# A change to a kernel

A Trainium2 kernel in raw Bass. Each change is traced through the code before it is run; then its result is given, and at the end why.

## The inputs

From the reference program:

~~~python
kernel_name = 'mk_gnn_ffn_d1_gnn_r32_635c2d'
~~~

The reference program's inputs, by name, type and shape:

~~~text
x: float32 [10000, 512]
src: int32 [5000]
dst: int32 [5000]
edge_type_2: int32 [5000]
L0_gnn_basis1: float32 [30, 512, 512]
L0_gnn_att1: float32 [2, 30]
L0_gnn_gate_w1: float32 [2, 512, 1]
L0_gnn_root1: float32 [512, 512]
L0_gnn_bias1: float32 [512]
L0_gnn_basis2: float32 [30, 512, 512]
L0_gnn_att2: float32 [2, 30]
L0_gnn_gate_w2: float32 [2, 512, 1]
L0_gnn_root2: float32 [512, 512]
L0_gnn_bias2: float32 [512]
L0_ffn_gate_w: float32 [8, 512]
L0_ffn_gate_b: float32 [8]
L0_ffn_sw1: float32 [2, 64, 512]
L0_ffn_sb1: float32 [2, 64]
L0_ffn_sw2: float32 [2, 512, 64]
L0_ffn_sb2: float32 [2, 512]
L0_ffn_rw1: float32 [8, 64, 512]
L0_ffn_rb1: float32 [8, 64]
L0_ffn_rw2: float32 [8, 512, 64]
L0_ffn_rb2: float32 [8, 512]
~~~

## The kernel

This version passes the check below. Parts that the changes do not touch are left out, as marked.

~~~python
from contextlib import ExitStack
import concourse.bass as bass
from concourse import mybir
F32 = mybir.dt.float32
F32R = mybir.dt.float32r
I32 = mybir.dt.int32
I16 = mybir.dt.int16
ALU = mybir.AluOpType
ACT = mybir.ActivationFunctionType
AX_X = mybir.AxisListType.X
P = 128
EPS = 1e-5
# ... lines 13 to 17 left out
    def times(self, a, b=0):
        c = a * self.k + b
        return c if self.i is None else self.i * (a * self.step) + c
# ... lines 21 to 23 left out
    def mod(self, n):
        assert self.step % n == 0
        return self.k % n
def wait(eng, sem, value):
    if not isinstance(value, int) or value > 0:
        eng.wait_ge(sem, value)
def gnn_moe_kernel(nc, x, src, dst, etype, basis, att, gate_w, root, bias,
                   moe_gate_wT, moe_gate_b, w1T, sb1, rb1, w2T, sb2, rb2, out):
    N, H = x.shape
    E = src.shape[0]
    KC = H // P
    QT = 4
    NB = basis[0].shape[0]
    R = att[0].shape[0]
    NE = rb1.shape[0]
    FH = w1T.shape[1]
    FC = FH // P
# ... lines 41 to 44 left out
    PW = 2 * P
# ... lines 46 to 49 left out
    ISUB = 120 // NB
# ... lines 51 to 70 left out
    w_dram = [nc.dram_tensor(f"w_dram{l}", (R * ISUB, P, H), F32, kind="Internal").ap() for l in range(2)]
    ctx = ExitStack()
    with ctx:
        base = nc.sbuf_base + (-nc.sbuf_base) % 64
        top = [base]
        def place(name, shape, dt=F32, at=None):
            size = 2 if dt == I16 else 4
            for n in shape[1:]:
                size *= n
            if at is None:
                at = top[0]
                top[0] = at + size + (-size) % 32
            return nc.alloc_sbuf_tensor_at(name, shape, dt, offset=at), at + size + (-size) % 32
        def sb(name, shape, dt=F32):
            return place(name, shape, dt)[0]
        ident = sb("ident", [P, P])
        ones_lower = sb("ones_lower", [P, PW])
        ones, lower = ones_lower[:, 0:P], ones_lower[:, P:PW]
        before = sb("before", [P, P])
# ... lines 90 to 103 left out
        mv = sb("mv", [P, 4, 2, 2])
        rstd = sb("rstd", [P, 4, 2])
        nmr = sb("nmr", [P, 4, 2])
        ebn = sb("ebn", [P, 4, 6])
        emv = sb("emv", [P, 4, 2])
        erstd = sb("erstd", [P, 4, 1])
        enmr = sb("enmr", [P, 4, 1])
        logit = sb("logit", [P, 4])
        gate = sb("gate", [P, 4])
        e_type = sb("e_type", [ER, EC], I32)
        e_src = sb("e_src", [ER, EC], I32)
        e_dst = sb("e_dst", [ER, EC], I32)
        e_rec = sb("e_rec", [ER, EC, 2], I32)
        e_zero = sb("e_zero", [ER, EC])
        e_scan = sb("e_scan", [ER, EC])
        e_f = sb("e_f", [ER, 4, EC])
        e_i = sb("e_i", [ER, 4, EC], I32)
        e_pos = sb("e_pos", [ER, EC], I32)
        e_iota = sb("e_iota", [ER, EC])
        n_col = sb("n_col", [P, 4], I32)
        minus_half = sb("minus_half", [P, 4])
        n_colf = sb("n_colf", [P, 4])
        t_iota = sb("t_iota", [P, NPAIR + 1])
        fill_rec = sb("fill_rec", [P, ET, 2], I32)
        zeros = sb("zeros", [P, H])
        gw = sb("gw", [P, KC, NE])
        gbias = sb("gbias", [P, NE])
        b1 = sb("b1", [P, FC])
        NR2 = NE + 2
        sel = sb("sel", [P, NE, 64], F32R)
        b2 = sb("b2", [P, H])
        b2lo = sb("b2lo", [P, H])
        b2r = sb("b2r", [P, H], F32R)
        lo_row = sb("lo_row", [P, 1])
        common = top[0]
        w1h, e1 = place("w1h", [P, KC, FH], F32R, at=common)
        w1l, e2 = place("w1l", [P, KC, FH], F32R, at=e1)
        w2l, e3 = place("w2l", [P, FC, H], F32R, at=e2)
        w2h, e4 = place("w2h", [P, FC, H], F32R, at=e3)
        stage_w1, _ = place("stage_w1", [P, KC, FH], at=e1)
        stage_w2, _ = place("stage_w2", [P, FC, H], at=e2)
        root1h, a1 = place("root1h", [P, KC, H], F32R, at=common)
        root1l, a2 = place("root1l", [P, KC, H], F32R, at=a1)
        basis_t, a3 = place("basis_t", [BP, 2, 4, H], at=a2)
        wevac, a4 = place("wevac", [P, 2, 2, H], at=a3)
        th_b, a5 = place("th_b", [P, 2, H], F32R, at=a3)
        tl_b, a6 = place("tl_b", [P, 2, H], F32R, at=a5)
        assert a6 <= a4 and e3 <= a3 <= e4
        late = max(e4, a4)
        top[0] = late
        root2h, root2l = sb("root2h", [P, KC, H], F32R), sb("root2l", [P, KC, H], F32R)
        root2_end = top[0]
        wrh, wrl = sb("wrh", [P, R * ISUB, H], F32R), sb("wrl", [P, R * ISUB, H], F32R)
        m_at = top[0]
        row_src = sb("row_src", [P, ET * P], I16)
        stage0, s1 = place("stage0", [P, KC, H], at=m_at)
        assert s1 <= top[0]
        late_out, _ = place("late_out", [P, 2, H], at=m_at)
        xy_at = top[0]
        xin = sb("xin", [P, 4, 2, H])
        yout_at = top[0]
        yout = sb("yout", [P, 2, 2, H])
        xn_at = top[0]
        xn_a = sb("xn_a", [P, 2, H])
        th_a, tl_a = sb("th", [P, 2, H], F32R), sb("tl", [P, 2, H], F32R)
        xe_at = top[0]
        gx = sb("gx", [P, 6, H])
        xn_e = sb("xn_e", [P, 4, H])
        eh_at = top[0]
        eh, el = sb("eh", [P, 2, H], F32R), sb("el", [P, 2, H], F32R)
        same_at = top[0]
        same = sb("same", [P, 2, 2, PW], F32R)
        msg = sb("msg", [P, 4, H])
        stage1, s2 = place("stage1", [P, KC, H], at=xe_at)
        assert s2 <= top[0]
        scratch_at = top[0]
        scratch = sb("scratch", [P, H])
        assert top[0] <= nc.sbuf_usable_end, (top[0], nc.sbuf_usable_end)
        th, tl = (th_a, th_b), (tl_a, tl_b)
        xr, f1 = place("xr", [P, 2, QT, H], at=xe_at)
        cwt, f2 = place("cwt", [P, 2, QT * P], F32R, at=f1)
        tn, f3 = place("tn", [P, QT, H], at=eh_at)
        zr, f4 = place("zr", [P, 4, QT, H], at=root2_end)
        tth, f5 = place("tth", [P, 2, KC, QT * P], F32R, at=late)
        ttl, f6 = place("ttl", [P, 2, KC, QT * P], F32R, at=xy_at)
        gel, f7 = place("gel", [P, 2, QT * P], at=yout_at)
        gsc, f8 = place("gsc", [P, 2, QT * P], at=f7)
        gth, f9 = place("gth", [P, FC, QT * P], F32R, at=m_at)
        gtl, f10 = place("gtl", [P, FC, QT * P], F32R, at=xn_at)
        lgt, f11 = place("lgt", [P, QT * P], at=f10)
        assert f2 <= eh_at and f3 <= same_at and f4 <= m_at and f5 <= root2_end
        assert f6 <= yout_at and f8 <= xn_at and f9 <= xy_at and f11 <= xe_at
        top[0] = same_at
        gwp = sb("gwp", [P, KC, P], F32R)
        lgs = sb("lgs", [P, QT, NE])
        qbn = sb("qbn", [P, 2, QT, 6])
        qmv = sb("qmv", [P, 2, QT, 2])
        qrstd = sb("qrstd", [P, 2, QT])
        qnmr = sb("qnmr", [P, 2, QT])
        lg = sb("lg", [P, QT, NE])
        lg2 = sb("lg2", [P, QT, NE])
        mx = sb("mx", [P, QT])
        ex = sb("ex", [P, QT, NE])
        sm = sb("sm", [P, QT])
        rc = sb("rc", [P, QT])
        pr = sb("pr", [P, QT, NE])
        mx8 = sb("mx8", [P, QT, 8])
        topv = sb("topv", [P, QT, 8])
# ... lines 212 to 222 stand in the diff
        s_small = sem("small_loaded")
        s_root = [sem("root1_loaded"), sem("root2_loaded")]
        s_pool = sem("pool_consts")
        s_const = sem("consts_made")
        s_apart = [sem("vector_waited"), sem("gpsimd_waited")]
        s_zero_rows = sem("trash_rows_zeroed")
        s_chain = sem("vector_chain")
        s_rooth = sem("root_hi")
        s_rootl = sem("root_lo")
        s_cnt = sem("relation_counted")
        s_pos = sem("positions_known")
        s_fill = sem("records_filled")
        s_rec = sem("record_scattered")
        s_recl = sem("records_loaded")
        s_slots = sem("slots_unpacked")
        s_turned = sem("src_slots_turned")
        s_row16 = sem("src_rows_evacuated")
        s_srow = sem("src_rows_stored")
        s_srcb = sem("src_rows_broadcast")
        s_same = sem("same_known")
        s_sidx = sem("scatter_rows_known")
        s_xin = [sem(f"tile_pair_loaded{i}") for i in range(4)]
        s_stat = sem("stats_known")
        s_norm = sem("tile_normalised")
        s_tp = sem("transposed")
        s_hi = sem("hi_written")
# ... lines 249 to 285 left out
        s_sm2 = sem("moe_small_loaded")
        s_qs = sem("moe_small_made")
# ... lines 288 to 297 left out
        s_bc = sem("weight_spread")
        s_gs = sem("weighted")
# ... lines 300 to 308 left out
        s_ct = sem("weights_ready")
        s_dn = sem("down_done")
        s_oe = sem("out_written")
# ... lines 312 to 406 left out
        def tiles_of(q):
            return QLAST if q.i is None and q.k == NQ - 1 else QT
# ... lines 409 to 412 left out
        def _(sp):
# ... lines 414 to 418 left out
            def load_basis(layer, c):
                rows = basis[layer].rearrange("b (s i) o -> (b s) i o", s=ISUB)
                sl = slice(4 * c.k, 4 * c.k + 4) if c.i is None else bass.ds(c.times(4), 4)
                cg = c + CS * layer
                for q in (slice(0, BMAIN), slice(BMAIN, BP)):
                    sp.dma_start(basis_t[q, cg.mod(2), :, :], rows[q, sl, :]).then_inc(s_bin[cg.mod(2)], 16)
            def store_w(layer, u):
                ug = u + CS // 2 * layer
                wait(sp, s_wv, ug.times(2, 2))
                rows = w_dram[layer].rearrange("m (u c j) o -> u j m c o", c=2, j=4)
                for j in range(4):
                    if u.i is None:
                        dst_rows = rows[u.k, j]
                    else:
                        dst_rows = rows[bass.ds(u.times(1), 1), j].rearrange("u m c o -> m (u c) o")
                    sp.dma_start(dst_rows, wevac[32 * j:32 * j + R * ISUB, ug.mod(2), :, :]).then_inc(s_wst[ug.mod(2)], 16)
            def step(st):
# ... lines 436 to 464 left out
                if st.t.i is None and st.t.k - chunk_end(st.layer) in (-3, 1):
# ... lines 466 to 470 left out
                    rows = slice(4 * first, 4 * last)
                    sp.dma_start(wrl[rows, :, :].bitcast(F32),
                                 w_dram[st.layer].rearrange("m i o -> i m o")[rows]).then_inc(s_wl, 16)
# ... lines 474 to 481 left out
            def zero_late_rows(layer):
                for table, r in zero_rows[layer]:
                    n = min(P, N + PW - r)
                    sp.dma_start(table[r:r + n, :], zeros[0:n, :]).then_inc(s_zero_rows, 16)
# ... lines 486 to 490 left out
                sp.dma_start(stage_w2[:], w2T.rearrange("(c p) d -> p c d", p=P)).then_inc(s_stw, 16)
            for t, a in ((e_type, etype), (e_src, src), (e_dst, dst)):
                sp.dma_start(t[:], a.rearrange("(p c) -> p c", p=ER)).then_inc(s_edges, 16)
            load_pair(SA, Pos(0))
            sp.dma_start(stage0[:], root[0].rearrange("(k p) o -> p k o", p=P)).then_inc(s_root[0], 16)
            for l in range(2):
                sp.dma_start(bias_b[l][:], bias[l].rearrange("(a d) -> a d", a=1).to_broadcast([P, H])).then_inc(s_small, 16)
                for s in range(R):
                    sp.dma_start(gatew[l][:, s, :], gate_w[l][s].rearrange("d a -> a d").to_broadcast([P, H])).then_inc(s_small, 16)
            for g in range(1, 4):
                load_pair(SA, Pos(g))
            for c in range(2):
                load_basis(0, Pos(c))
            sp.dma_start(stage1[:], root[1].rearrange("(k p) o -> p k o", p=P)).then_inc(s_root[1], 16)
            sp.wait_ge(s_const, 1)
            sp.dma_start(records.rearrange("(p t) c -> p t c", p=P), fill_rec[:]).then_inc(s_fill, 16)
            zero_late_rows(0)
            sp.dma_start(gw[:], moe_gate_wT.rearrange("(k p) e -> p k e", p=P)).then_inc(s_sm2, 16)
            sp.dma_start(gbias[:], moe_gate_b.rearrange("(a e) -> a e", a=1).to_broadcast([P, NE])).then_inc(s_sm2, 16)
            sp.dma_start(b1[:, 0:1], sb1.rearrange("n (f a) -> (n f) a", a=1)).then_inc(s_sm2, 16)
            for c in range(1, FC):
                sp.dma_start(b1[:, c:c + 1], rb1[2 * c - 2:2 * c, :].rearrange("e (f a) -> (e f) a", a=1)).then_inc(s_sm2, 16)
            for i in range(3):
                sp.dma_start(b2[i * NR2:i * NR2 + NE, :], rb2).then_inc(s_sm2, 16)
                sp.dma_start(b2[i * NR2 + NE:(i + 1) * NR2, :], sb2).then_inc(s_sm2, 16)
            walk(sp, SA, step)
            flush_stores(SA)
# ... lines 518 to 523 stand in the diff
            def q_rows(table, q):
                if q.i is None and q.k == NQ - 1:
                    return table[N - QLAST * P:N, :].rearrange("(p j) d -> p j d", j=QLAST)
                groups = table[0:QT * P * (NQ - 1), :].rearrange("(q p j) d -> q p j d", p=P, j=QT)
                if q.i is None:
                    return groups[q.k]
                return groups[bass.ds(q.times(1), 1)].rearrange("q p j d -> p (q j) d")
            def q_tiles(q):
                return QLAST if q.i is None and q.k == NQ - 1 else QT
            def load_group(q):
                if q.i is None and q.k >= NQ:
                    return
                load_z(q)
                load_x(q)
            def load_z(q):
                n = q_tiles(q)
                wait(sp, s_ost[q.mod(4)], q.div(4).times(16))
                sp.dma_start(zr[:, q.mod(4), 0:n, :], q_rows(z, q)).then_inc(s_zin[q.mod(4)], 16)
            def load_x(q):
                n = q_tiles(q)
                wait(sp, s_zx, q.times(1, -1))
                sp.dma_start(xr[:, q.mod(2), 0:n, :], q_rows(x, q)).then_inc(s_xr[q.mod(2)], 16)
            def store_group(q):
                n = q_tiles(q)
                wait(sp, s_oe, q.times(QT, n))
                if n != QT:
# ... lines 550 to 572 left out
        def _(pool):
            pool.memset(ident[:], 0.0).then_inc(s_pool, 1)
            pool.memset(ones[:], 1.0).then_inc(s_pool, 1)
            pool.memset(zeros[:], 0.0).then_inc(s_pool, 1)
# ... lines 577 to 583 left out
            pool.memset(lo_row[:], 1.0).then_inc(s_pool, 1)
            pool.memset(minus_half[:], -0.5)
            pool.memset(b2lo[:], 0.0).then_inc(s_pool, 1)
            pool.memset(b2[:], 0.0).then_inc(s_pool, 1)
            pool.wait_ge(s_pool, 10)
            pool.affine_select(out=ident[:], in_=ident[:], compare_op=ALU.not_equal, fill=1.0, base=0,
# ... lines 590 to 596 left out
            pool.affine_select(out=lo_row[:], in_=lo_row[:], compare_op=ALU.is_ge, fill=0.0, base=-NR2,
                               pattern=[[0, 1]], channel_multiplier=1).then_inc(s_pool, 1)
            pool.wait_ge(s_pool, 15)
            pool.affine_select(out=lo_row[:], in_=lo_row[:], compare_op=ALU.is_ge, fill=0.0, base=2 * NR2 - 1,
                               pattern=[[0, 1]], channel_multiplier=-1).then_inc(s_pool, 1)
            picks = b2lo[:, :].rearrange("p (e f) -> p e f", f=64)
            pool.affine_select(out=picks, in_=picks, compare_op=ALU.not_equal, fill=1.0, base=0,
                               pattern=[[-1, NE], [0, 64]], channel_multiplier=1).then_inc(s_pool, 1)
            pool.wait_ge(s_pool, 17)
            pool.affine_select(out=picks, in_=picks, compare_op=ALU.not_equal, fill=1.0, base=-2 * NR2,
                               pattern=[[-1, NE], [0, 64]], channel_multiplier=1).then_inc(s_pool, 1)
            pool.wait_ge(s_pool, 18)
            pool.tensor_copy(sel[:], picks).then_inc(s_pool, 1)
            pool.wait_ge(s_pool, 19)
            pool.sem_inc(s_const, 1)
            for l in range(2):
                for r in range(R):
                    pool.dma_start(att_c[:, l, r:r + 1],
                                   att[l][r].rearrange("(b a) -> b a", a=1).to_broadcast([NB, ISUB])
                                   .rearrange("b (s a) -> b s a", a=1)).then_inc(s_recl, 16)
            def rstd_of(r, m, mean, var, key, index, done):
# ... lines 618 to 622 left out
                for i in range(n):
                    ins = pool.tensor_scalar(m[:, i:i + 1], mean[:, i:i + 1], r[:, i:i + 1], -1.0, ALU.mult, ALU.mult)
                ins.then_inc(done, 1)
# ... lines 626 to 658 left out
            pool.dma_start(row_src[:],
                           src_rows.rearrange("(a t) p -> a (t p)", a=1).to_broadcast([P, ET * P])).then_inc(s_srcb, 16)
# ... lines 661 to 722 left out
            def add_late2(g):
                rows, k = late2_buffer(g)
                pool.wait_ge(s_y, NT + 2 * g + 2)
                pool.dma_start(pair_rows(z, Pos(g), 2), rows, accum_op=ALU.add).then_inc(s_late2[k], 16)
# ... lines 727 to 731 left out
            def group_rstd(q):
                s, n = q.mod(2), tiles_of(q)
# ... lines 734 to 736 left out
            def add_x(q):
                n = tiles_of(q)
# ... lines 739 to 755 left out
        def _(act):
            act.wait_ge(s_root[0], 16)
            act.activation(root1h[:], stage0[:], ACT.Copy).then_inc(s_rooth, 1)
# ... lines 759 to 767 left out
            def hi(st):
# ... lines 769 to 771 left out
                f = ACT.Relu if st.layer else ACT.Copy
                act.activation(th_a[:, s, :], tpb[s][:], f).then_inc(s_hi, 1)
            def edge_hi(pr):
                for b in range(2):
                    wait(act, s_tp, pr.T + b + 1)
                    wait(act, s_mm, pr.T - 2)
                    act.activation(th[pr.own][:, b, :], tpb[(pr.T + b) % 2][:], ACT.Copy).then_inc(s_hi, 1)
# ... lines 779 to 791 left out
            def edge_gated(pr):
# ... lines 793 to 798 left out
                for j in range(2):
                    act.activation(eh[:, j, :], xn_e[:, s + j, :], ACT.Copy, scale=gate[:, s + j:s + j + 1]).then_inc(s_eh, 1)
            def message(pr, j):
# ... lines 802 to 804 left out
                act.activation(msg[:, e % 4, :], outb[(pr.T + j) % 2][:], ACT.Copy).then_inc(s_msg, 1)
            def w_evac(c):
# ... lines 807 to 810 left out
                act.activation(wevac[:, u.mod(2), c.mod(2), :], wb[c.mod(2)][:], ACT.Copy).then_inc(s_wv, 1)
            def w_hi(layer, m):
                act.wait_ge(s_wl, 32 * (layer + 1))
                act.activation(wrh[:, m, :], wrl[:, m, :].bitcast(F32), ACT.Copy).then_inc(s_wh, 1)
            def expert_hi(n):
                act.wait_ge(s_stw, 32)
                o, i = (w1h, stage_w1) if n < FC else (w2h, stage_w2)
                m = slice(512 * (n % FC), 512 * (n % FC) + 512)
                o, i = (t[:].rearrange("p k f -> p (k f)")[:, m] for t in (o, i))
                act.activation(o, i, ACT.Copy).then_inc(s_ewh, 1)
# ... lines 821 to 834 left out
            def step(st):
# ... lines 836 to 846 left out
                if st.t.i is None:
                    if st.phase == SA and st.t.k == 1:
                        act.wait_ge(s_root[1], 16)
                        act.activation(root2h[:], stage1[:], ACT.Copy).then_inc(s_rooth, 1)
# ... lines 851 to 876 left out
            def q_norm(q):
                n = tiles_of(q)
# ... lines 879 to 884 left out
            def q_hi(q, k):
                n = tiles_of(q)
# ... lines 887 to 889 left out
                act.activation(tth[:, q.mod(2), k, 0:n * P], tpb[k % 2][:, 0:n * P], ACT.Copy).then_inc(s_qth, 1)
            def gelu(q, c):
                n = tiles_of(q) * P
                u = 5 * q.k + c
                wait(act, s_up, q.times(FC, c + 1))
                wait(act, s_gl, q.times(FC, c - 1))
                act.activation(gel[:, u % 2, 0:n], outb[u % 2][:, 0:n], ACT.Gelu,
                               bias=b1[:, c:c + 1]).then_inc(s_ge, 1)
            def g_hi(q, c):
                n = tiles_of(q) * P
                if c == 0:
                    wait(act, s_ge, q.times(FC, 1))
                    wait(act, s_dn, q.times(QT))
                    source = gel[:, (5 * q.k) % 2, 0:n]
                else:
                    wait(act, s_gs, q.times(NE // 2, c))
                    source = gsc[:, (c - 1) % 2, 0:n]
                act.activation(gth[:, c, 0:n], source, ACT.Copy).then_inc(s_gh, 1)
            def q_exp(q):
                n = tiles_of(q)
                wait(act, s_l2, q.times(1, 1))
                act.activation(ex[:, 0:n, :], lg2[:, 0:n, :], ACT.Exp).then_inc(s_ex, 1)
            def q_logits(q):
                n = tiles_of(q) * P
                wait(act, s_lg, q.times(1, 1))
                act.activation(lgt[:, 0:n], bank[7][:, 0:n], ACT.Copy).then_inc(s_lgt, 1)
# ... lines 916 to 922 stand in the diff
                    gelu(q, c)
                    if c == 0:
                        g_hi(q, c)
                    if c < KC and not missing(nxt):
                        q_hi(nxt, c)
                    if c:
                        g_hi(q, c)
                if not missing(nxt):
                    q_logits(nxt)
                if not missing(q + 2):
                    q_norm(q + 2)
                if not missing(nxt):
                    q_exp(nxt)
                    q_weights(nxt)
            for i in range(LATE2):
                if i + 1 < LATE2:
                    hi(late2_steps[i + 1])
                if i < FC:
                    expert_hi(FC + i)
            q_norm(Pos(0))
            late2_added(act)
            for k in range(KC):
                q_hi(Pos(0), k)
            q_logits(Pos(0))
            q_exp(Pos(0))
            q_norm(Pos(1))
# ... lines 949 to 951 left out
        def _(pe):
            def product(out_ap, hi_t, lo_t, hi_m, lo_m, ks, start=True, stop=True):
                ks = list(ks)
                for k in ks:
                    for a, b in ((hi_t, hi_m), (lo_t, hi_m), (hi_t, lo_m)):
                        first = start and k == ks[0] and a is hi_t and b is hi_m
                        last = stop and k == ks[-1] and b is lo_m
                        ins = pe.matmul(out_ap, a(k), b(k), start=first, stop=last)
                return ins
            pe.wait_ge(s_const, 1)
            pe.wait_ge(s_cnt, 1)
            pe.matmul(cnt[0:ER, 0:1], before[0:ER, 0:ER], e_scan[:, EC - 1:EC], start=True, stop=True)
            pe.matmul(cnt[:, 1:2], ones[0:ER, :], e_scan[:, EC - 1:EC], start=True, stop=True).then_inc(s_cnt, 1)
            def transpose(st):
                s = st.T.mod(2)
                wait(pe, s_lo, st.T.times(1, -1))
                if st.layer == 0:
                    wait(pe, s_norm, st.n.times(1, 1))
                    source = xn_a[:, st.t.mod(2), :]
                else:
                    if st.t.mod(2) == 0:
                        wait(pe, s_xin[st.gg.mod(4)], st.gg.div(4).times(16, 16))
                    source = xin[:, st.gg.mod(4), st.t.mod(2), :]
                for k in range(KC):
                    ins = pe.transpose(tpb[s][:, k * P:(k + 1) * P], source[:, k * P:(k + 1) * P], ident[:])
                ins.then_inc(s_tp, 1)
            def edge_turn(pr):
                wait(pe, s_same, 2 * pr.U + 2)
                wait(pe, s_el, pr.e + 2)
                for b in range(2):
                    wait(pe, s_lo, pr.T + b - 1)
                    for k in (2 * b, 2 * b + 1):
                        o = tpb[(pr.T + b) % 2][:, (k % 2) * PW:(k % 2 + 1) * PW]
                        for j in range(2):
                            m = same[:, pr.U % 2, j, :]
                            pe.matmul(o, eh[:, j, k * P:(k + 1) * P], m, start=j == 0, stop=False)
                            ins = pe.matmul(o, el[:, j, k * P:(k + 1) * P], m, start=False, stop=j == 1)
                    ins.then_inc(s_tp, 1)
# ... lines 990 to 1014 left out
            def w_rows(c, layer):
                wait(pe, s_bin[c.mod(2)], c.div(2).times(32, 32))
                wait(pe, s_wv, c.times(1, -1))
                for j in range(4):
                    ins = pe.matmul(wb[c.mod(2)][32 * j:32 * j + 32, :], att_block[layer][:], basis_t[:, c.mod(2), j, :],
                                    start=True, stop=True, tile_position=(0, 32 * j))
                ins.then_inc(s_w, 1)
            def step(st):
                a1 = later(st, 1)
                lead = lead_in(st)
                if st.phase == SA and st.t.i is None and st.t.k == TURN_AT:
                    pe.wait_ge(s_slots, 2)
                    pe.transpose(bank[7][0:ET, 0:P], src_slot[:], ident[:]).then_inc(s_turned, 1)
# ... lines 1028 to 1058 left out
                pair_step(SD, u)
            transpose(late2_steps[0])
            for st in late2_steps:
                if not is_tail(st):
                    transpose(Step(SE, st.t + 1))
                multiply(st)
            scattered(pe, 1)
            pe.wait_ge(s_y, 2 * NT)
            pe.wait_ge(s_ewl, 2 * FC)
            pe.wait_ge(s_qs, 1)
            def q_transpose(q, k):
                n = tiles_of(q)
                if k == 0:
                    wait(pe, s_qn, q.times(QT, n))
                wait(pe, s_qtl, q.times(KC, k - 1))
                if k < 2:
                    wait(pe, s_oe, q.times(QT, k - 1 - QT))
                for j in range(n):
                    ins = pe.transpose(tpb[k % 2][:, j * P:(j + 1) * P], tn[:, j, k * P:(k + 1) * P], ident[:])
                ins.then_inc(s_qtp, 1)
            def up(q, c):
                n = tiles_of(q) * P
                u = 5 * q.k + c
                if c == 0:
                    wait(pe, s_qtl, q.times(KC, KC))
                wait(pe, s_ge, q.times(FC, c - 1))
# ... lines 1085 to 1100 stand in the diff
                        ins = pe.matmul(bank[7][:, 0:n], gwp[:, k, :], t[:, s, k, 0:n],
                                        start=k + part == 0, stop=k + part == KC)
                ins.then_inc(s_lg, 1)
            def logits_by_token(q):
                wait(pe, s_lgt, q.times(1, 1))
                for j in range(tiles_of(q)):
                    ins = pe.transpose(bank[7][:, j * P:(j + 1) * P], lgt[:, j * P:(j + 1) * P], ident[:])
                ins.then_inc(s_lgx, 1)
# ... lines 1109 to 1121 stand in the diff
                    ins = product(o, lambda k: gth[:, k, j * P:(j + 1) * P], lambda k: gtl[:, k, j * P:(j + 1) * P],
                                  lambda k: w2h[:, k, :], lambda k: w2l[:, k, :], [c], start=False, stop=c == FC - 1)
                ins.then_inc(s_dn, 1)
            def group(q):
                nxt = q + 1
# ... lines 1127 to 1138 stand in the diff
                        logits_by_token(nxt)
                if not missing(nxt):
                    transpose_weights(nxt)
            for k in range(KC):
                q_transpose(Pos(0), k)
            logits(Pos(0))
            up(Pos(0), 0)
            logits_by_token(Pos(0))
            up(Pos(0), 1)
            transpose_weights(Pos(0))
            walk_groups(pe, group)
        @block.vector
        def _(dve):
            chained = [0]
            def link(ins):
                chained[0] += 1
                ins.then_inc(s_chain, 1)
                dve.wait_ge(s_chain, chained[0])
            dve.wait_ge(s_edges, 48)
            dve.wait_ge(s_const, 1)
            link(dve.tensor_scalar(e_zero[:], e_type[:], 0, None, ALU.is_equal))
            dve.tensor_tensor_scan(e_scan[:], ones[0:ER, 0:EC], e_zero[:], 0.0, ALU.mult, ALU.add).then_inc(s_cnt, 1)
            dve.tensor_copy(e_rec[:, :, 0], e_src[:])
            link(dve.tensor_copy(e_rec[:, :, 1], e_dst[:]))
            dve.wait_ge(s_cnt, 2)
            dve.tensor_copy(n_colf[0:ER, 0:1], cnt[0:ER, 0:1])
            link(dve.tensor_copy(n_colf[:, 1:2], cnt[:, 1:2]))
            link(dve.tensor_copy(n_col[:, 0:1], n_colf[:, 1:2]))
            link(dve.tensor_scalar(n_col[:, 1:2], n_col[:, 0:1], PW - 1, None, ALU.add))
            link(dve.tensor_scalar(n_col[:, 2:3], n_col[:, 1:2], 8, None, ALU.logical_shift_right))
            link(dve.tensor_copy(n_colf[:, 2:3], n_col[:, 2:3]))
            dve.tensor_scalar(rel[:], t_iota[:], n_colf[:, 2:3], None, ALU.is_ge)
            link(dve.tensor_scalar(n_colf[:, 3:4], n_colf[:, 2:3], float(PW), None, ALU.mult))
            link(dve.tensor_tensor(e_f[:, 0, :], e_scan[:], e_zero[:], ALU.subtract))
            link(dve.tensor_scalar(e_f[:, 0, :], e_f[:, 0, :], n_colf[0:ER, 0:1], None, ALU.add))
            link(dve.tensor_tensor(e_f[:, 1, :], e_iota[:], e_f[:, 0, :], ALU.subtract))
            link(dve.tensor_scalar(e_f[:, 1, :], e_f[:, 1, :], n_colf[0:ER, 3:4], None, ALU.add))
            link(dve.tensor_tensor(e_f[:, 2, :], e_f[:, 0, :], e_f[:, 1, :], ALU.subtract))
            link(dve.tensor_tensor(e_f[:, 2, :], e_f[:, 2, :], e_zero[:], ALU.mult))
            link(dve.tensor_tensor(e_i[:, 0, :], e_f[:, 2, :], e_f[:, 1, :], ALU.add))
            dve.tensor_scalar(e_i[:, 1, :], e_i[:, 0, :], P - 1, None, ALU.bitwise_and)
            link(dve.tensor_scalar(e_i[:, 2, :], e_i[:, 0, :], 7, None, ALU.logical_shift_right))
# ... lines 1181 to 1183 left out
            link(dve.tensor_reduce(sub_mask[:], ident[0:BP, 0:BP].rearrange("p (b s) -> p s b", s=ISUB), AX_X, ALU.add))
            for l in range(2):
                link(dve.memset(att_block[l][:], 0.0))
                for r in range(R):
                    ins = dve.tensor_scalar(att_block[l][:, r * ISUB:(r + 1) * ISUB], sub_mask[:], att_c[:, l, r:r + 1],
                                            None, ALU.mult)
                link(ins)
# ... lines 1191 to 1200 left out
            def lo(st):
                wait(dve, s_hi, st.T.times(1, 1))
                s = st.T.mod(2)
                if st.layer:
                    ins = dve.scalar_tensor_tensor(out=tl_a[:, s, :], in0=tpb[s][:], scalar=0.0, in1=th_a[:, s, :].bitcast(F32),
                                                   op0=ALU.max, op1=ALU.subtract)
                else:
                    ins = dve.tensor_tensor(tl_a[:, s, :], tpb[s][:], th_a[:, s, :].bitcast(F32), ALU.subtract)
                ins.then_inc(s_lo, 1)
            def edge_turned_lo(pr):
                for b in range(2):
                    wait(dve, s_hi, pr.T + b + 1)
                    dve.tensor_tensor(tl[pr.own][:, b, :], tpb[(pr.T + b) % 2][:], th[pr.own][:, b, :].bitcast(F32),
                                      ALU.subtract).then_inc(s_lo, 1)
# ... lines 1215 to 1232 left out
            def edge_stats(pr):
# ... lines 1234 to 1241 left out
                s = slice(pr.two, pr.two + 2)
                dve.wait_ge(s_eag, pr.e + 2)
                dve.tensor_scalar(erstd[:, s, 0], emv[:, s, 1], EPS, None, ALU.add).then_inc(s_ers, 1)
            def edge_shift(pr):
                s = slice(pr.two, pr.two + 2)
# ... lines 1247 to 1258 left out
            def edge_lo(pr):
                for j in range(2):
                    s = pr.two + j
                    dve.wait_ge(s_eh, pr.e + j + 1)
                    dve.scalar_tensor_tensor(out=el[:, j, :], in0=xn_e[:, s, :], scalar=gate[:, s:s + 1],
                                             in1=eh[:, j, :].bitcast(F32), op0=ALU.mult, op1=ALU.subtract).then_inc(s_el, 1)
            def edge_same(pr):
                if pr.U > 1:
                    dve.wait_ge(s_tp, pr.T - 2 if pr.u > 1 else (pr.u + 1) * 2 + B0 + ET - 4)
                rows = row_src[:, pr.u * PW:(pr.u + 1) * PW]
                for j in range(2):
                    t = 2 * pr.u + j
                    dve.tensor_scalar(same[:, pr.U % 2, j, :], rows, src_slot[:, t:t + 1], None,
                                      ALU.is_equal).then_inc(s_same, 1)
            def w_lo(layer, m):
                dve.wait_ge(s_wh, R * ISUB * layer + m + 1)
                dve.tensor_tensor(wrl[:, m, :], wrl[:, m, :].bitcast(F32), wrh[:, m, :].bitcast(F32),
                                  ALU.subtract).then_inc(s_wlo, 1)
            def expert_lo(n):
                dve.wait_ge(s_ewh, n + 1)
                o, i, h = (w1l, stage_w1, w1h) if n < FC else (w2l, stage_w2, w2h)
                m = slice(512 * (n % FC), 512 * (n % FC) + 512)
                o, i, h = (t[:].rearrange("p k f -> p (k f)")[:, m] for t in (o, i, h))
                dve.tensor_tensor(o, i, h.bitcast(F32), ALU.subtract).then_inc(s_ewl, 1)
# ... lines 1283 to 1290 left out
            def scatter_rows():
                dve.wait_ge(s_dup, ET)
                link(dve.tensor_scalar(keep[:], dups[:], 0.5, None, ALU.is_lt))
                link(dve.tensor_tensor(dups[:], src_slot[:], trash_f[:], ALU.subtract))
                link(dve.tensor_tensor(dups[:], dups[:], keep[:], ALU.mult))
# ... lines 1296 to 1315 left out
            def step(st):
# ... lines 1317 to 1328 left out
                if st.t.i is None:
                    if st.phase == SA and st.t.k == 1:
                        dve.wait_ge(s_rooth, 2)
                        dve.tensor_tensor(root2l[:], stage1[:], root2h[:].bitcast(F32), ALU.subtract).then_inc(s_rootl, 1)
                    if st.phase == SA and st.t.k == TURN_AT + 1:
                        dve.wait_ge(s_turned, 1)
                        dve.tensor_copy(src_row16[:], bank[7][0:ET, 0:P]).then_inc(s_row16, 1)
                    if st.phase == SA and st.t.k == REPEATS_AT:
                        dve.wait_ge(s_srcb, 16)
                    if st.phase == SA and REPEATS_AT <= st.t.k < REPEATS_AT + ET // 3:
                        find_repeats(3 * (st.t.k - REPEATS_AT), 3)
                    if st.phase == SA and st.t.k == REPEATS_AT + ET // 3:
                        scatter_rows()
                    if 0 <= st.t.k - W_SPLIT_AT[st.layer] < R * ISUB // 2:
                        for m in range(2):
                            w_lo(st.layer, 2 * (st.t.k - W_SPLIT_AT[st.layer]) + m)
                if lead:
                    pair_step(*lead)
            for t in range(2):
                pair_stats(Step(SA, Pos(t)))
            dve.wait_ge(s_rooth, 1)
            dve.tensor_tensor(root1l[:], stage0[:], root1h[:].bitcast(F32), ALU.subtract).then_inc(s_rootl, 1)
            for t in range(2, 4):
                pair_stats(Step(SA, Pos(t)))
            lo(Step(SA, Pos(0)))
            walk(dve, SA, step)
            for u in range(NPAIR):
                pair_step(SB, u)
            lo(late_steps[0])
            for st in late_steps:
                if not is_tail(st):
                    lo(Step(SL, st.t + 1))
                y_out(st)
            lo(Step(SC, Pos(0)))
            walk(dve, SC, step)
# ... lines 1364 to 1370 stand in the diff
                link(dve.scalar_tensor_tensor(out=b2r[:], in0=b2lo[:], scalar=lo_row[:, 0:1], in1=b2r[:].bitcast(F32),
                                              op0=ALU.mult, op1=ALU.add))
            def router_tiles():
                scattered(dve, 1)
# ... lines 1375 to 1387 stand in the diff
                for j in js:
                    if j == 0:
                        wait(dve, s_zx, q.times(1, 1))
                    dve.bn_stats(qbn[:, s, j, :], zr[:, q.mod(4), j, :]).then_inc(s_qbn, 1)
                if done:
                    n = tiles_of(q)
                    wait_apart(dve, s_qbn, q.times(QT, n))
                    for j in range(n):
                        dve.bn_aggr(qmv[:, s, j, :], qbn[:, s, j, :]).then_inc(s_qag, 1)
            def q_lo(q, k):
                n, s = tiles_of(q) * P, q.mod(2)
                wait(dve, s_qth, q.times(KC, k + 1))
                dve.tensor_tensor(ttl[:, s, k, 0:n], tpb[k % 2][:, 0:n], tth[:, s, k, 0:n].bitcast(F32),
                                  ALU.subtract).then_inc(s_qtl, 1)
# ... lines 1402 to 1409 stand in the diff
                wait(dve, s_gh, q.times(FC, c + 1))
                source = gel[:, (5 * q.k) % 2, 0:n] if c == 0 else gsc[:, (c - 1) % 2, 0:n]
                dve.tensor_tensor(gtl[:, c, 0:n], source, gth[:, c, 0:n].bitcast(F32), ALU.subtract).then_inc(s_gl, 1)
            def steps(q, total):
                done = [0]
                def chain(ins, last=False):
                    done[0] += 1
                    ins.then_inc(s_rt, 1)
                    wait_apart(dve, s_rt, q.times(total, done[0]))
                return chain, done
            ROUTER = 14
            def route_a(q, chain):
                n = tiles_of(q)
                wait(dve, s_lgx, q.times(1, 1))
                parts = bank[7][:, 0:n * P].rearrange("p (j k e) -> p j e k", k=P // NE, e=NE)[:, :, :, 0:2]
                chain(dve.tensor_reduce(lgs[:, 0:n, :], parts, AX_X, ALU.add))
                chain(dve.tensor_tensor(lg[:, 0:n, :], lgs[:, 0:n, :],
                                        gbias[:].rearrange("p (a e) -> p a e", a=1).to_broadcast([P, n, NE]), ALU.add))
                chain(dve.tensor_reduce(mx[:, 0:n], lg[:, 0:n, :], AX_X, ALU.max))
                wait(dve, s_ex, q.times(1))
                dve.tensor_tensor(lg2[:, 0:n, :], lg[:, 0:n, :],
                                  mx[:, 0:n].rearrange("p (j a) -> p j a", a=1).to_broadcast([P, n, NE]),
                                  ALU.subtract).then_inc(s_l2, 1)
            def route_b(q, chain):
                n = tiles_of(q)
                wait(dve, s_ex, q.times(1, 1))
                chain(dve.tensor_reduce(sm[:, 0:n], ex[:, 0:n, :], AX_X, ALU.add))
                chain(dve.reciprocal(rc[:, 0:n], sm[:, 0:n]))
                chain(dve.tensor_tensor(pr[:, 0:n, :], ex[:, 0:n, :],
                                        rc[:, 0:n].rearrange("p (j a) -> p j a", a=1).to_broadcast([P, n, NE]), ALU.mult))
                for j in range(n):
                    ins = dve.max(mx8[:, j, :], pr[:, j, :])
                chain(ins)
                chain(dve.tensor_copy(topv[:, 0:n, 0:2], mx8[:, 0:n, 0:2]))
                for j in range(n):
                    ins = dve.match_replace(rest[:, j, :], topv[:, j, :], pr[:, j, :], 0.0)
                chain(ins)
# ... lines 1447 to 1455 stand in the diff
                zt = zr[:, q.mod(4), j, :]
                dve.tensor_tensor(zt, downb[j][:], zt, ALU.add).then_inc(s_oe, 1)
            def group(q):
                nxt, nn = q + 1, q + 2
                for c in range(FC):
                    if c:
                        weigh(q, c)
                    else:
                        g_lo(q, c)
                    if c < KC and not missing(nxt):
                        q_lo(nxt, c)
                    if c:
                        g_lo(q, c)
                    if not missing(nn) and c < tiles_of(nn):
                        q_stats(nn, [c], c == tiles_of(nn) - 1)
                chain, _ = steps(nxt, ROUTER)
                if not missing(nxt):
                    route_a(nxt, chain)
                q_out(q, 0)
                if not missing(nxt):
                    route_b(nxt, chain)
                for j in range(1, tiles_of(q)):
                    q_out(q, j)
            def add_first():
                dve.wait_ge(s_xr[0], 16)
                dve.wait_ge(s_zin[0], 16)
                for j in range(QT):
                    ins = dve.tensor_tensor(zr[:, 0, j, :], zr[:, 0, j, :], xr[:, 0, j, :], ALU.add)
                ins.then_inc(s_zx, 1)
            lo(late2_steps[0])
            for i, st in enumerate(late2_steps):
# ... lines 1487 to 1489 left out
                if i < FC:
                    expert_lo(FC + i)
                elif i == FC:
                    bias_rows()
                elif i == FC + 1:
                    router_tiles()
                elif i == FC + 2:
                    add_first()
                elif i == FC + 3:
# ... lines 1499 to 1502 left out
            chain, _ = steps(Pos(0), ROUTER)
            route_a(Pos(0), chain)
            q_stats(Pos(1), range(QT), True)
            route_b(Pos(0), chain)
# ... lines 1507 to 1535 left out
~~~

## The check

Each version is built for the chip and then run in the instruction-level simulator with its race detector on. The run must end, and the outputs must be finite and agree with the reference within bounds. A version can fail by a data race, a semaphore race, a deadlock, NaN or inf, wrong values, a read of memory that it has not written, or a refusal by the build. The simulator fills memory that was never written with NaN and refuses most reads of bytes that still belong to an earlier tile. The race detector takes semaphore waits and drains, with what follows from them, as order. Queue order serves between TensorE's matmuls and transposes, except in the row-tile case below; on another engine it does not order a compute instruction's write after an earlier compute instruction's read, whatever the distance. It also counts as data races, when nothing orders them, two engines on one PSUM bank and 32-partition quadrant, reads included; two matmuls from different row tiles of one tiling mode into one bank and quadrant; and two Pool instructions in which different Q7 cores both read or both write the same 16 partitions, the cores being counted from each operand's start partition. A wait on an engine's compute instruction covers its earlier compute instructions. Most reads of SBUF or PSUM bytes last written under another tensor's name are refused, padding included.

## Change 1, to the kernel above

~~~diff
--- before.py
+++ after.py
@@ -212,11 +212,12 @@
         rest = sb("rest", [P, QT, NE])
         cw = sb("cw", [P, QT, NE])
         cwh = sb("cwh", [P, QT, NE], F32R)
-        cw3 = sb("cw3", [P, QT, 3, NR2])
+        cw3 = sb("cw3", [P, QT, 4, P // 4])
         assert top[0] <= scratch_at, (top[0], scratch_at)
         bank = [ctx.enter_context(nc.psum_tensor(f"bank{i}", [P, 512], F32)) for i in range(8)]
         tpb, outb, wb, cnt = bank[0:2], bank[2:4], bank[4:6], bank[6]
         downb = [*wb, *tpb]
+        spreadb = [bank[7], *wb, cnt]
         def sem(name):
             return ctx.enter_context(nc.semaphore(name))
         s_edges = sem("edges_loaded")
@@ -518,6 +519,11 @@
             for c in range(2):
                 load_basis(1, Pos(c))
             zero_late_rows(1)
+            sp.wait_ge(s_sm2, 16 * (2 + FC + 6))
+            for r in range(1, 4):
+                rows = slice(32 * r, 32 * r + 32)
+                for t in (sel[:].bitcast(F32), b2[:], lo_row[:]):
+                    sp.dma_start(t[rows], t[0:32]).then_inc(s_sm2, 16)
             walk(sp, SC, step)
             flush_stores(SC)
             load_experts()
@@ -916,7 +922,7 @@
             def q_weights(q):
                 n = tiles_of(q) * P
                 wait(act, s_cwt, q.times(1, 1))
-                act.activation(cwt[0:3 * NR2, q.mod(2), 0:n], bank[7][0:3 * NR2, 0:n], ACT.Copy).then_inc(s_ct, 1)
+                act.activation(cwt[:, q.mod(2), 0:n], bank[7][:, 0:n], ACT.Copy).then_inc(s_ct, 1)
             def group(q):
                 nxt = q + 1
                 for c in range(FC):
@@ -1085,16 +1091,20 @@
                 s = q.mod(2)
                 product(outb[u % 2][:, 0:n], lambda k: w1h[:, k, c * P:(c + 1) * P], lambda k: w1l[:, k, c * P:(c + 1) * P],
                         lambda k: tth[:, s, k, 0:n], lambda k: ttl[:, s, k, 0:n], range(KC)).then_inc(s_up, 1)
-            def spread(q, c):
+            def spread(q):
                 n = tiles_of(q) * P
-                if c == 1:
-                    wait(pe, s_ct, q.times(1, 1))
-                wait(pe, s_gs, q.times(NE // 2, c - 1))
-                pe.matmul(cnt[:, 0:n], sel[:, 2 * c - 2:2 * c, :].rearrange("p e f -> p (e f)"), cwt[:, q.mod(2), 0:n],
-                          start=True, stop=True).then_inc(s_bc, 1)
+                wait(pe, s_ct, q.times(1, 1))
+                wait(pe, s_gs, q.times(NE // 2))
+                wait(pe, s_oe, q.times(QT, 2 - QT))
+                for r in range(4):
+                    rows = slice(32 * r, 32 * r + 32)
+                    ins = pe.matmul(spreadb[r][:, 0:n], sel[rows, 2 * r:2 * r + 2, :].rearrange("p e f -> p (e f)"),
+                                    cwt[rows, q.mod(2), 0:n], start=True, stop=True)
+                ins.then_inc(s_bc, 1)
             def logits(q):
                 wait(pe, s_qtl, q.times(KC, KC))
                 wait(pe, s_ct, q.times(1))
+                wait(pe, s_gs, q.times(NE // 2, 1 - NE // 2))
                 n, s = tiles_of(q) * P, q.mod(2)
                 for k in range(KC):
                     for part, t in enumerate((tth, ttl)):
@@ -1109,13 +1119,17 @@
             def transpose_weights(q):
                 wait(pe, s_cw3, q.times(1, 1))
                 for j in range(tiles_of(q)):
-                    ins = pe.transpose(bank[7][0:3 * NR2, j * P:(j + 1) * P],
-                                       cw3[:, j, :, :].rearrange("p a b -> p (a b)"), ident[:])
+                    ins = pe.transpose(bank[7][:, j * P:(j + 1) * P],
+                                       cw3[:, j, :, :].rearrange("p r c -> p (r c)"), ident[:])
                 ins.then_inc(s_cwt, 1)
+            def biases(q):
+                wait(pe, s_oe, q.times(QT))
+                wait(pe, s_gs, q.times(NE // 2, 3))
+                for j in range(tiles_of(q)):
+                    rows = slice(32 * j, 32 * j + 32)
+                    pe.matmul(downb[j][:], cwt[rows, q.mod(2), j * P:(j + 1) * P], b2r[rows, :], start=True, stop=False)
             def down(q, j):
-                wait(pe, s_oe, q.times(QT, j - 3))
                 o = downb[j][:]
-                pe.matmul(o, cwt[:, q.mod(2), j * P:(j + 1) * P], b2r[:], start=True, stop=False)
                 for c in range(FC):
                     if j == 0:
                         wait(pe, s_gl, q.times(FC, c + 1))
@@ -1127,12 +1141,13 @@
                 for c in range(FC):
                     if q.i is not None or q.k or c > 1:
                         up(q, c)
-                    if c:
-                        spread(q, c)
+                    if c == 1:
+                        spread(q)
                     if c < KC and not missing(nxt):
                         q_transpose(nxt, c)
                 if not missing(nxt):
                     logits(nxt)
+                biases(q)
                 for j in range(tiles_of(q)):
                     down(q, j)
                     if j == 0 and not missing(nxt):
@@ -1364,7 +1379,7 @@
             for u in range(NPAIR):
                 pair_step(SD, u)
             def bias_rows():
-                dve.wait_ge(s_sm2, 16 * (2 + FC + 6))
+                dve.wait_ge(s_sm2, 16 * (2 + FC + 6 + 9))
                 link(dve.tensor_copy(b2r[:], b2[:]))
                 link(dve.tensor_tensor(b2lo[:], b2[:], b2r[:].bitcast(F32), ALU.subtract))
                 link(dve.tensor_tensor(b2lo[:], b2lo[:], b2r[:].bitcast(F32), ALU.subtract))
@@ -1375,13 +1390,13 @@
                 dve.memset(topv[:], -1.0)
                 for k in range(KC):
                     dve.tensor_copy(gwp[:, k, :], zeros[:, 0:P])
-                for i in range(2):
-                    ins = dve.tensor_copy(cwt[:, i, :], zeros[:])
-                link(ins)
+                dve.tensor_copy(cw3[:].rearrange("p j r c -> p (j r c)"), zeros[:])
+                dve.drain()
                 link(dve.tensor_copy(gwp[:, :, 0:NE], gw[:]))
                 dve.tensor_tensor(gwp[:, :, NE:2 * NE], gw[:], gwp[:, :, 0:NE].bitcast(F32), ALU.subtract)
-                dve.memset(cw3[:, :, 0:2, :], 1.0)
-                dve.memset(cw3[:, :, 2, :], 0.0).then_inc(s_qs, 1)
+                for i in range(2):
+                    ins = dve.memset(cw3[:, :, :, i * NR2 + NE:(i + 1) * NR2], 1.0)
+                ins.then_inc(s_qs, 1)
                 dve.wait_ge(s_qs, 1)
             def q_stats(q, js, done):
                 s = q.mod(2)
@@ -1402,8 +1417,9 @@
             def weigh(q, c):
                 n = tiles_of(q) * P
                 wait(dve, s_ge, q.times(FC, c + 1))
-                wait(dve, s_bc, q.times(NE // 2, c))
-                dve.tensor_tensor(gsc[:, (c - 1) % 2, 0:n], gel[:, (5 * q.k + c) % 2, 0:n], cnt[:, 0:n],
+                if c == 1:
+                    wait(dve, s_bc, q.times(1, 1))
+                dve.tensor_tensor(gsc[:, (c - 1) % 2, 0:n], gel[:, (5 * q.k + c) % 2, 0:n], spreadb[c - 1][:, 0:n],
                                   ALU.mult).then_inc(s_gs, 1)
             def g_lo(q, c):
                 n = tiles_of(q) * P
@@ -1447,9 +1463,11 @@
                 chain(dve.tensor_tensor(cw[:, 0:n, :], pr[:, 0:n, :], rest[:, 0:n, :], ALU.subtract))
                 chain(dve.tensor_copy(cwh[:, 0:n, :], cw[:, 0:n, :]))
                 wait(dve, s_cwt, q.times(1))
-                chain(dve.tensor_copy(cw3[:, 0:n, 0, 0:NE], cwh[:, 0:n, :].bitcast(F32)))
-                chain(dve.tensor_copy(cw3[:, 0:n, 1, 0:NE], cwh[:, 0:n, :].bitcast(F32)))
-                chain(dve.tensor_tensor(cw3[:, 0:n, 2, 0:NE], cw[:, 0:n, :], cwh[:, 0:n, :].bitcast(F32), ALU.subtract))
+                full, high = (t.rearrange("p j (a e) -> p j a e", a=1).to_broadcast([P, n, 4, NE])
+                              for t in (cw[:, 0:n, :], cwh[:, 0:n, :].bitcast(F32)))
+                chain(dve.tensor_copy(cw3[:, 0:n, :, 0:NE], high))
+                chain(dve.tensor_copy(cw3[:, 0:n, :, NR2:NR2 + NE], high))
+                chain(dve.tensor_tensor(cw3[:, 0:n, :, 2 * NR2:2 * NR2 + NE], full, high, ALU.subtract))
                 dve.sem_inc(s_cw3, 1)
             def q_out(q, j):
                 wait(dve, s_dn, q.times(QT, j + 1))
~~~

### Trace

1. Hunks, in order.
- `cw3` becomes `[P, QT, 4, 32]`; `spreadb` names banks 7, 4, 5, 6.
- SP adds nine SBUF-to-SBUF DMAs copying partitions 0:32 of `sel`, `b2`, `lo_row` to three other quadrants, on `s_sm2`.
- `q_weights` evacuates all 128 rows of bank 7.
- `spread(q)` issues four K=32 matmuls, with one `s_bc` increment per group. `logits` gains an `s_gs` wait.
- `transpose_weights` turns 128 columns. `biases(q)` issues K=32 bias matmuls into `downb`; `down` loses its bias and its `s_oe` wait.
- The group order changes, and `bias_rows` waits for nine more DMAs.
- `router_tiles` zeroes `cw3` instead of `cwt`, drains, and sets ones columns.
- `weigh` reads `spreadb[c-1]` and waits on `s_bc` only at c=1.
- `route_b` writes `cw3` through broadcasts.

2. Constants. `5 * q.k` and `FC` counts give FC=5; the spread for c=1..4 takes two experts each, so NE=8 and NR2=10. Banks and `zeros` give H=512, KC=4.

3. Does `cw3` fit? From `same_at`: gwp 2048, lgs 128, qbn 192, qmv 64, qrstd 32, qnmr 32, lg 128, lg2 128, mx 32, ex 128, sm 32, rc 32, pr 128, mx8 128, topv 128, rest 128, cw 128, cwh 128 make 3744. `cw3` then runs to 5792, against 4096+8192=12288 before `scratch_at`. The old `cw3` ended at 4224, already inside `msg` slot 0 (4096..6144), and the new one stays in that slot. `scattered(dve, 1)` precedes its first write; its body is left out.

4. Is every byte of `cw3` written before the transpose? `cw3[:]` flattened is 512 words, matched by `zeros[:]`. After `dve.drain()`, columns 8:10 and 18:20 become 1.0. Each 32-block is high 0:8, ones 8:10, high 10:18, ones 18:20, low 20:28, zeros 28:32. The drain orders the overlapping DVE writes, and `s_qs` on the last memset covers both memsets for PE and DVE.

5. Do the values agree? `b2` rows 0:30 hold three copies, made high, low, high by `lo_row` being one at rows 10..19. The block gives wh·bh + wh·bl + wl·bh plus shared high and low. `sel` has ones at p=e and p=20+e, so it spreads wh+wl. Quadrant r uses experts 2r, 2r+1, the old 2c-2:2c with c=r+1. The replicated rows make each quadrant equal to quadrant 0. Rows 30 and 31 of `b2` come from the Pool memset and are zero. The values match.

6. Replication DMAs. Pool finished `sel`, `lo_row` and the `b2` memset before `s_const`, which SP waited for. The thirteen `s_sm2` DMAs (2+5+6) are waited at 208 before the nine, so a wait of 208 elsewhere has only one set of increments to meet it. `bias_rows` waits 16·22=352. PE reads `sel` only after `s_qs`, raised in `router_tiles` at i=FC+1, after `bias_rows` at i=FC. The `sel` copy is bitcast to F32 on both ends, so it does not cast; the Trainium skill says a cast needs the Pool queue. Whether a verifier objects to a float32r operand last written by a DMA is not stated there. The contents are exactly 0 and 1.

7. `cwt` is no longer zeroed. `q_weights` writes all 128 partitions for 0:n and readers take 0:n columns, so no stale `xn_e` byte is read. Its first write follows `s_cwt` ← PE ← `s_cw3` ← DVE, behind DVE's earlier edge work. The slot reuse at q+2 follows `s_cwt` from a PE transpose issued after `biases(q)`.

8. Spread banks. At q=0 the waits on 0 and -2 fall away. At q=3: `s_ct`≥4 (bank 7 evacuated), `s_gs`≥12 (all weighed reads of group 2, bank 6 included), `s_oe`≥10 (`q_out(2,0)` and `q_out(2,1)`, banks 4 and 5). The four row tiles hit four distinct banks. DVE waits for `s_bc`≥4, on the last matmul; the Trainium skill's TensorE page calls a single increment on the last tile sound.

9. Same-mode row tiles in one bank: spread r=1 uses tile 32 in bank 4, bias j=0 uses tile 0 there. `biases` waits `s_gs`≥4q+3, so `weigh` c=1..3 finished reading banks 7, 4, 5, and those came after `s_bc`. Bank 5 (tile 64 against tile 32) is closed likewise. In reverse, `s_oe`≥4q-2 orders spread after the previous biases. Bank 6 always gets tile 96, bank 7 always tile 0.

10. Banks 0 and 1 in `biases`: `logits(nxt)` has waited `s_qtl` for all four chunks, and `s_oe`≥4q covers the prior outputs. With nxt missing, only the outputs matter. Nothing printed between `biases` and `down` writes them; `logits_by_token` uses bank 7. The next `q_transpose` waits `s_oe` 4g-1 and 4g, still right. Bias and product use different tiling modes, the full-array matmul includes the bias rows, and MATMULs complete in order; `start=True` clears only its own bank.

11. Bank 7 for `logits(nxt)`: `s_gs`≥4(q+1)-3=4q+1 means `weigh(q,1)` is done. For Pos(0) it is -3, skipped.

12. Lost waits in `weigh`. The old `s_bc` wait at c also ordered DVE's earlier reads of `gsc`. Does weigh(q,3), writing `gsc[0]`, race g_lo(q,1)? It waits `s_ge`≥5q+4, and gelu(q,3) waited `s_gl`≥5q+2, which is g_lo(q,1). For c=4, `s_gl`≥5q+3 covers g_lo(q,2); for c=1, 5q covers g_lo(q-1,3); for c=2, 5q+1 covers g_lo(q-1,4). ScalarE's reads are covered by `s_gh`. The surviving wait carries the order.

13. Deadlock: all ups and transposes of group q are issued before `logits` and `biases`, so DVE can reach weigh(q,3). `s_oe`≥4q comes from DVE's previous group, whose downs were issued earlier. `spread` needs q_out(q-1,1), which follows a `route_b` that PE already waited for. `ROUTER` stays 14, since three chained copies replace three.

14. Operand legality. `cw3` writes have three free dimensions, which suits the three 3-D patterns of tensor_tensor. The K=32 operands start at 0/32/64/96, allowed row positions, and lhs and rhs start alike. No explicit `tile_position` is passed; how the builder derives one for row 96 is not shown.

15. Weighing: no order is missing in the printed lines. The riskiest access is the reuse of banks 4 and 5 by different row tiles, closed by `wait(pe, s_gs, q.times(NE // 2, 3))` and the `s_oe` wait in `spread`. The residual risk is a build refusal over the float32r `sel` copy or the implied tile at row 96. A pass is expected.

Verdict before the run: it passes the check (chance of passing: 77 in 100).

### Result

The version passed the check.

## Why change 1 passed

A near version read memory that it had not written, or went out of bounds:

~~~text
RuntimeError: Attempt to read data for sbuf tensor sel_f_98 (id: 55) accessed memory that's potentially conflicting with
  - sel_97 (line 83, 
~~~

From that version to this one:

~~~diff
--- before.py
+++ after.py
@@ -131,7 +131,5 @@
         b1 = sb("b1", [P, FC])
         NR2 = NE + 2
-        sel_at = top[0]
         sel = sb("sel", [P, NE, 64], F32R)
-        sel_f, _ = place("sel_f", [P, NE, 64], at=sel_at)
         b2 = sb("b2", [P, H])
         b2lo = sb("b2lo", [P, H])
@@ -525,5 +523,5 @@
             for r in range(1, 4):
                 rows = slice(32 * r, 32 * r + 32)
-                for t in (sel_f, b2, lo_row):
+                for t in (sel[:].bitcast(F32), b2[:], lo_row[:]):
                     sp.dma_start(t[rows], t[0:32]).then_inc(s_sm2, 16)
             walk(sp, SC, step)
~~~

The new SP copies replicate rows 0:32 of `sel`, `b2` and `lo_row` into the other three quadrants. The bytes of `sel` were written by `pool.tensor_copy(sel[:], picks)` under the name `sel`.

The fragile point is the name used to view those F32R bytes as F32. This version uses `for t in (sel[:].bitcast(F32), b2[:], lo_row[:])`. A bitcast keeps the tensor, so the DMA's read and write, and the later PE read `sel[rows, 2 * r:2 * r + 2, :]`, all stay under one name.

The near version placed a second tensor, `sel_f`, at `sel_at` and copied through it. Its message names a read of `sel_f_98` that conflicts with `sel_97`, most likely the source `t[0:32]` of the first copy. The check states the deciding rule: most reads of SBUF or PSUM bytes last written under another tensor's name are refused. Apart from `b2` and `lo_row` now being passed as `b2[:]` and `lo_row[:]`, under the same names as before, the two versions differ only in this.

Order is kept by `sp.wait_ge(s_const, 1)` before the copies, by `sp.wait_ge(s_sm2, 16 * (2 + FC + 6))`, which holds the copies of `b2` until its loads have landed, and by the raised `dve.wait_ge(s_sm2, 16 * (2 + FC + 6 + 9))`, that is 352 for 22 DMAs. The reused banks 4 and 5 are kept apart by `wait(pe, s_gs, q.times(NE // 2, 3))` and `wait(pe, s_oe, q.times(QT, 2 - QT))`.

On a chip. No chip run of this version is shown, and a pass in the simulator leaves that open.

The trace in hindsight. The forecast was right. Steps 8, 9 and 12 closed the real ordering risks. Step 6 reached the deciding line but weighed only casting and an F32R verifier; it never named the rule on tensor names, so the near version's fault went unseen.

Step 9 is false in "Bank 6 always gets tile 96". Bank 6 is `cnt`, and the counting matmuls read `before[0:ER, 0:ER]` and `ones[0:ER, :]`, whose rows start at 0. This is harmless: with K=125 against K=32 they are in a different tiling mode from `spread`, and DVE waits for `s_cnt` and evacuates them at the start.

Recounted and right: 3744 and 5792 bytes, 208 and 352, the q=3 values 12 and 10, and 14 chained steps.

The pass settles, for the build and simulator, the bitcast copy and the implied row tile at 96. Step 3 left `scattered` unseen.

To carry over. When an added DMA needs another dtype view of bytes already written, check that it goes through a bitcast of the same tensor and not a second tensor placed at that address. When full-array matmuls become row tiles, check each reused PSUM bank and quadrant for a wait or an explicit drain between matmuls of different row tiles of one tiling mode.
